# A change to a kernel

A Trainium2 kernel in raw Bass. Each change is traced through the code before it is run; then its result is given, and at the end why.

## The inputs

From the reference program:

~~~python
kernel_name = 'mk_conv_seq_d2_conv_nchw512_0d2925'
_drawn_inputs = setup_inputs
def setup_inputs(seed: int = 0):
    np.random.seed(seed)
    _w = jnp.asarray
    def _rec_inputs():
        import jax
        import jax.numpy as jnp
        _gk = jax.random.key(seed)
        x = 7.22e-05 + 1 * jax.random.normal(jax.random.fold_in(_gk, 1), (4, 512, 64, 64), jnp.float32)
        return x
    x = _rec_inputs()
    def _L0_conv_setup():
        import jax, jax.numpy as jnp
        import numpy as np
        B, C, H, W = (4, 512, 64, 64)
        CI = C // 4
        key = jax.random.key(seed)
        ks = jax.random.split(key, 9)
        s = 1.0 / np.sqrt(C)
        si = 1.0 / np.sqrt(CI)
        return {'x': jax.random.normal(ks[0], (B, C, H, W), dtype=jnp.float32), 'wq': jax.random.uniform(ks[1], (CI, C), jnp.float32, -s, s), 'bq': jax.random.uniform(ks[2], (CI,), jnp.float32, -s, s), 'wk': jax.random.uniform(ks[3], (CI, C), jnp.float32, -s, s), 'bk': jax.random.uniform(ks[4], (CI,), jnp.float32, -s, s), 'wv': jax.random.uniform(ks[5], (CI, C), jnp.float32, -s, s), 'bv': jax.random.uniform(ks[6], (CI,), jnp.float32, -s, s), 'wo': jax.random.uniform(ks[7], (C, CI), jnp.float32, -si, si), 'bo': jax.random.uniform(ks[8], (C,), jnp.float32, -si, si)}
    _L0_conv_all = _L0_conv_setup()
    _L0_conv_in = {k: v for k, v in _L0_conv_all.items() if k in ('wq', 'bq', 'wk', 'bk', 'wv', 'bv', 'wo', 'bo', )}
    del _L0_conv_all
    def _L1_conv_setup():
        import jax, jax.numpy as jnp
        import numpy as np
        CB = 4
        CD = 128
        key = jax.random.key(seed)
        kx, kw = jax.random.split(key)
        x = jax.random.normal(kx, (8, 512, 128, 128), dtype=jnp.float32)
        wc = jax.random.normal(kw, (CB, CD, CD), dtype=jnp.float32) * 0.02
        return {'x': x, 'wc': wc}
    _L1_conv_all = _L1_conv_setup()
    _L1_conv_in = {k: v for k, v in _L1_conv_all.items() if k in ('wc', )}
    del _L1_conv_all
    return {
        "x": x,
        "L0_conv_wq": _L0_conv_in["wq"],
        "L0_conv_bq": _L0_conv_in["bq"],
        "L0_conv_wk": _L0_conv_in["wk"],
        "L0_conv_bk": _L0_conv_in["bk"],
        "L0_conv_wv": _L0_conv_in["wv"],
        "L0_conv_bv": _L0_conv_in["bv"],
        "L0_conv_wo": _L0_conv_in["wo"],
        "L0_conv_bo": _L0_conv_in["bo"],
        "L1_conv_wc": _L1_conv_in["wc"],
    }
def setup_inputs(seed=0):
    import zlib
    import numpy as np
    out = dict(_drawn_inputs(seed))
    spreads = {}
    factors = {'L0_conv_bq': 4.046, 'L0_conv_bk': 8.0, 'L0_conv_bv': 3.607}
    for name, (base, spread) in spreads.items():
        noise = np.random.default_rng([zlib.crc32(name.encode()), seed]).standard_normal(out[name].shape)
        drawn = base * np.exp(spread * noise) if base else spread * noise
        out[name] = jnp.asarray(drawn.astype(out[name].dtype))
    for name, factor in factors.items():
        out[name] = (out[name] * factor).astype(out[name].dtype)
    return out
~~~

## The kernel

This version passes the check below. Parts that the changes do not touch are left out, as marked.

~~~python
import concourse.bass as bass
from concourse import mybir
from contextlib import ExitStack
def attention_conv_kernel(nc: bass.Bass, x: bass.AP, wq: bass.AP, bq: bass.AP, wk: bass.AP,
                          bk: bass.AP, wv: bass.AP, bv: bass.AP, wo: bass.AP, bo: bass.AP,
                          wc: bass.AP, out: bass.AP):
    fp32 = mybir.dt.float32
    fp32r = mybir.dt.float32r
    ALU = mybir.AluOpType
    ACT = mybir.ActivationFunctionType
    AX = mybir.AxisListType
    B, C, H, W = x.shape
    N = H * W
    P = 128
    CT = C // P
    QC = 512
    CHUNKS = N // QC
    PAIRS = N // P // 2
    PT = QC // P
    G = B * CHUNKS
    LAST = PAIRS - 1
# ... lines 22 to 33 left out
    xs_dram = [nc.dram_tensor(f"xs_{part}_scratch", [G, P, CT, QC], fp32, kind="Internal").ap()
# ... lines 35 to 40 left out
    with ctx:
        def sb(name, shape, dt=fp32):
            return ctx.enter_context(nc.sbuf_tensor(name, shape, dt))
        def sem(name):
            return ctx.enter_context(nc.semaphore(name))
# ... lines 46 to 51 left out
        woM_hi = sb("woM_hi", [P, CT, P], fp32r)
        woM_lo = sb("woM_lo", [P, CT, P], fp32r)
# ... lines 54 to 59 left out
        ones = sb("ones", [P, 1])
        ones_r = sb("ones_r", [P, P], fp32r)
        s_sb = sb("s_sb", [P, PAIRS, 2, QC])
# ... lines 63 to 71 left out
        x_last_hi = k_hi[:, 0:CT * QC].rearrange("p (c n) -> p c n", c=CT)
        x_last_lo = k_lo[:, 0:CT * QC].rearrange("p (c n) -> p c n", c=CT)
# ... lines 74 to 81 left out
        stage_lo = sb("stage_lo", [P, QC], fp32r)
        stage_nat = sb("stage_nat", [P, QC])
        even_hi = sb("even_hi", [P, 2, QC], fp32r)
        even_lo = sb("even_lo", [P, 2, QC], fp32r)
        sum_hi, sum_lo = even_hi[:, 0, :], even_lo[:, 0, :]
        odd_hi = sb("odd_hi", [P, QC], fp32r)
        odd_lo = sb("odd_lo", [P, QC], fp32r)
# ... lines 89 to 94 stand in the diff
        sum_sb = sb("sum_sb", [P, QC])
        warm = sb("warm", [P, 1])
        rsum_all = sb("rsum_all", [P, QC])
        nat_sum = rsum_all
        a_hi = sb("a_hi", [P, QC], fp32r)
        a_lo = sb("a_lo", [P, QC], fp32r)
        def bank(name, shape):
            return ctx.enter_context(nc.psum_tensor(name, shape, fp32))
        s_ps = bank("s_ps", [P, 2, 2, QC])
        p_ps = bank("p_ps", [P, 2, QC])
        pv_ps = bank("pv_ps", [P, QC])
        w_ps = bank("w_ps", [P, QC])
# ... lines 107 to 113 stand in the diff
        w_loaded = [sem(f"w_loaded{i}") for i in range(3)]
        b_loaded = sem("b_loaded")
        w2_loaded = sem("w2_loaded")
# ... lines 117 to 122 left out
        x00_loaded = [sem(f"x00_loaded{c}") for c in range(CT)]
        x0_lo_done = sem("x0_lo_done")
        x0_lo_pool = sem("x0_lo_pool")
# ... lines 126 to 132 stand in the diff
        v_loaded = [sem(f"v_loaded{t}") for t in range(CHUNKS)]
        q_spilled = sem("q_spilled")
        k_spilled = sem("k_spilled")
# ... lines 136 to 157 left out
        max_done = sem("max_done")
# ... lines 159 to 171 left out
        pv_done = sem("pv_done")
        total_done = sem("total_done")
        total_hi_done = sem("total_hi_done")
        total_lo_done = sem("total_lo_done")
        sumb_ready = sem("sumb_ready")
# ... lines 177 to 183 stand in the diff
        a_done = sem("a_done")
        a_hi_done = sem("a_hi_done")
        a_lo_done = sem("a_lo_done")
        y_ready = sem("y_ready")
        y_saved = sem("y_saved")
# ... lines 189 to 195 left out
        V_OUT_AT = 5
        K_AT = {7: (0,), 8: (1, 2), 9: (3,)}
# ... lines 198 to 203 stand in the diff
        A_AT = 3
        HALVES = (slice(0, QC // 2), slice(QC // 2, QC))
        DVE_SUBS = (2, 4, 6, 10, 12, 14)
        POOL_SUBS = tuple(p for p in range(PAIRS) if p not in DVE_SUBS)
        XS_AT = 5
        NAT_LAG = 3
        def xy_count(m):
# ... lines 211 to 218 left out
        def _(sp):
            def x_part(n, c):
                return x_v[:, n // CHUNKS, c, (n % CHUNKS) * QC:(n % CHUNKS + 1) * QC]
            def load_first(n):
                sp.dma_start(s_sb[:, 2 * n:2 * n + 2, :, :].rearrange("p a b n -> p (a b) n"),
# ... lines 224 to 238 left out
            def load_q(m):
                sp.wait_ge(q_spilled, 32 * m)
                sp.wait_ge(s_ready, PAIRS * m)
                sp.dma_start(q_hi[:, :].bitcast(fp32), q_dram[0][m]).then_inc(q_loaded, 16)
                sp.dma_start(q_lo[:, :].bitcast(fp32), q_dram[1][m]).then_inc(q_loaded, 16)
            def reload_k(n):
                t = n % CHUNKS
                sp.wait_ge(s_ready, PAIRS * (n - t - 1) + 2 * t + 2)
# ... lines 247 to 249 left out
            def reload_v(n):
                t = n % CHUNKS
                sp.wait_ge(pv_done, PAIRS * (n - t - 1) + 2 * t + 2)
# ... lines 253 to 259 left out
            def spill_m():
                sp.wait_ge(m_split_lo, 1)
                for to, of in zip(m_dram, (M_sb, M_hi.bitcast(fp32), M_lo.bitcast(fp32))):
                    sp.dma_start(to, of).then_inc(m_spilled, 16)
                sp.wait_ge(m_spilled, 16 * 3)
                sp.dma_start(M_nat, m_dram[0]).then_inc(m_loaded, 16)
            def load_split_m():
                sp.wait_ge(y_ready, CT * CHUNKS)
                sp.dma_start(M_hi.bitcast(fp32), m_dram[1]).then_inc(m_loaded, 16)
                sp.dma_start(M_lo.bitcast(fp32), m_dram[2]).then_inc(m_loaded, 16)
            def spill_xs(n):
                sp.wait_ge(xs_edge_lo, XS_EDGE * (n - CHUNKS + 1))
                sp.wait_ge(xs_lo_done, xs_lo_count(n - CHUNKS, CT - 1))
                sp.dma_start(xs_dram[0][n], xs_hi[:, :, :].bitcast(fp32)).then_inc(xs_spilled, 16)
                sp.dma_start(xs_dram[1][n], xs_lo[:, :, :].bitcast(fp32)).then_inc(xs_spilled, 16)
            def load_xs(m, c, project):
# ... lines 276 to 279 left out
                else:
                    sp.wait_ge(y_ready, CT * (m - 1) + c + 1)
# ... lines 282 to 285 left out
                sp.dma_start(xs_hi[:, c, :].bitcast(fp32), xs_dram[0][m, :, c, :]).then_inc(xy_loaded[c], 16)
                sp.dma_start(xs_lo[:, c, :].bitcast(fp32), xs_dram[1][m, :, c, :]).then_inc(xy_loaded[c], 16)
            def load_xk(g, parts):
                n = g + CHUNKS
                if g:
                    sp.wait_ge(vx_ready, n)
                    sp.wait_ge(xs_edge_lo, XS_EDGE * g)
                    if max(parts) >= XS_EDGE:
# ... lines 294 to 299 stand in the diff
                             of).then_inc(y_stored[c], 16)
            def period(g):
                t = g % CHUNKS
                project = g < G - CHUNKS
# ... lines 304 to 311 left out
                for p in range(PAIRS):
                    if g and project and p in XS_IN_AT:
                        for c in XS_IN_AT[p]:
                            load_xs(g - 1, c, project)
                    if not project and p == 0:
                        for c in range(CT):
                            load_xs(g - 1, c, project)
                    if project and p == V_OUT_AT:
                        spill_v(n)
                    if project and p == K_OUT_AT:
                        spill_k(n)
                    if project and p == XS_OUT_AT:
# ... lines 324 to 326 left out
                    if project and p == Q_OUT_AT:
                        spill_q(n)
                    if more and p % 2 and p < LAST and t == CHUNKS - 2:
# ... lines 330 to 332 left out
                    if more and p % 2 == 0 and p and t == CHUNKS - 1:
                        reload_v(g + p // 2)
# ... lines 335 to 346 stand in the diff
                if g:
                    store(g - 1, 0, y_of[0])
# ... lines 349 to 355 left out
            def load_first_part(c):
                sp.dma_start(s_sb[:, c // 2, c % 2, :], x_v[:, 0, c, 0:QC]).then_inc(x00_loaded[c], 16)
# ... lines 358 to 390 left out
        def _(pe):
            for i, to in ((1, w_ps[:, :]), (0, p_ps[:, 0, :]), (2, p_ps[:, 1, :])):
# ... lines 393 to 395 left out
                for c in range(CT):
                    mm = pe.transpose(to[:, c * P:(c + 1) * P], w_nat[:, i, c * P:(c + 1) * P],
                                      ident[:, :])
                mm.then_inc(setup_ps, 1)
            def second_weights(t):
# ... lines 401 to 409 left out
                for i in range(CT):
# ... lines 411 to 414 left out
                    mm = pe.matmul(pv_ps[:, i:i + 1], M_sb[:, i, :], bo_c[:, i:i + 1],
                                   start=False, stop=True)
                mm.then_inc(setup_ps, 1)
            def split_product(o, a_lo, a_hi, b_lo, b_hi, start, stop):
                pe.matmul(o, a_lo, b_hi, start=start, stop=False)
                pe.matmul(o, a_hi, b_lo, start=False, stop=False)
                return pe.matmul(o, a_hi, b_hi, start=False, stop=stop)
# ... lines 422 to 433 left out
            def project_k(c, n, start=False, g=None):
# ... lines 435 to 438 left out
                mm = split_product(w_ps[:, :], wT_lo[:, 1, c, :], wT_hi[:, 1, c, :], xs_lo[:, c, :],
                                   xs_hi[:, c, :], start=(c == 0), stop=(c == CT - 1))
                if c == CT - 1:
                    mm.then_inc(kx_ready, 1)
# ... lines 443 to 449 left out
            def project_v(k, of, to):
                for c in range(CT):
                    mm = pe.matmul(to[:, k * P:(k + 1) * P], of[:, c, k * P:(k + 1) * P], wvT[:, c, :],
                                   start=(c == 0), stop=(c == CT - 1))
                if k == PT - 1:
                    mm.then_inc(vx_ready, 1)
            def scores(p, m):
                for h in range(2):
                    keys = slice((2 * p + h) * P, (2 * p + h + 1) * P)
                    mm = split_product(s_ps[:, p % 2, h, :], k_lo[:, keys], k_hi[:, keys],
                                       q_lo[:, :], q_hi[:, :], start=True, stop=True)
                mm.then_inc(s_ready, 1)
            def values(p, g):
                for i, h in tiles(p):
                    lo, hi = (odd_lo[:, :], odd_hi[:, :]) if p % 2 else (even_lo[:, h, :], even_hi[:, h, :])
                    pe.wait_ge(p_lo_done, TILES * g + i + 1)
                    mm = split_product(pv_ps[:, :], v_lo[:, i, :], v_hi[:, i, :], lo, hi,
                                       start=(i == 0), stop=False)
                if p % 2:
                    pe.wait_ge(expn_done, CHUNKS * g + p // 2 + 1)
                    mm = pe.matmul(pv_ps[:, :], v_nat[:, p // 2, :], odd_nat[:, p // 2 % 2, :], start=False,
                                   stop=(p == LAST))
                mm.then_inc(pv_done, 1)
            def layer2(c, raw, to):
                if raw:
                    pe.matmul(to, M_nat[:, c, :], xs_hi[:, c, :].bitcast(fp32), start=True, stop=False)
                else:
                    split_product(to, M_lo[:, c, :], M_hi[:, c, :], xs_lo[:, c, :], xs_hi[:, c, :],
                                  start=True, stop=False)
                split_product(to, woM_lo[:, c, :], woM_hi[:, c, :], a_lo[:, :], a_hi[:, :],
                              start=False, stop=True).then_inc(y_ready, 1)
            def max_transpose(m):
                pe.wait_ge(max_folded, m + 1)
                for k in range(PT):
                    mm = pe.transpose(maxt_ps[:, k, :], max_sb[:, 0, k * P:(k + 1) * P], ident[:, :])
                mm.then_inc(maxt_ready, 1)
            def broadcast_column(to, column):
                for k in range(PT):
                    mm = pe.matmul(to[:, k * P:(k + 1) * P], column[:, k:k + 1].broadcast_to([P, P]),
                                   ident[:, :], start=True, stop=True)
                return mm
# ... lines 491 to 500 stand in the diff
                layer2(1, False, y_ps[1])
# ... lines 502 to 513 stand in the diff
                n = g + CHUNKS
                y = not first
                for p in range(PAIRS):
                    if project and p == 2:
                        for k in V_AHEAD_SCORES:
                            project_v(k, x_raw, w_ps)
                    if ahead:
                        if p == 0:
                            pe.wait_ge(q_loaded, 32 * (g + 1))
                        if p == 1:
                            if y:
                                pe.wait_ge(rsum_done, g)
                            pe.wait_ge(maxb_saved, g + 1)
                        if p >= 2:
                            pe.wait_ge(max_done, PAIRS * (g + 1) + p - 1)
# ... lines 529 to 531 left out
                    if p:
# ... lines 533 to 540 left out
                        if p == 1 and y:
                            pe.wait_ge(a_done, g)
# ... lines 543 to 548 left out
                    if not project and p == Y_FIRST_AT:
                        pe.wait_ge(xy_loaded[0], xy_count(g - 1))
                        pe.wait_ge(a_lo_done, g)
# ... lines 552 to 566 left out
                if y:
# ... lines 568 to 570 left out
                    pe.wait_ge(a_lo_done, g)
# ... lines 572 to 583 left out
                sum_broadcast(g)
# ... lines 585 to 588 left out
                if ahead:
                    values(LAST, g)
            def layer2_x(m, c):
# ... lines 592 to 600 stand in the diff
                    if p % 2 == 0:
                        pe.wait_ge(v_loaded[p // 2], 48 * (B - 1) + 16)
                    for h in range(2):
                        pe.wait_ge(exp_last_done, p + 2 if p else h + 1)
                        key = (2 * p + h) % PT
                        mm = pe.matmul(pv_ps[:, :], v_raw[p // 2][:, key * P:(key + 1) * P], s_sb[:, p, h, :],
                                       start=(p + h == 0), stop=(p + h == LAST + 1))
                    mm.then_inc(pv_done, 1)
                pe.wait_ge(a_lo_done, g)
                pe.wait_ge(rsum_done, g)
                pe.wait_ge(dve_sub_done, len(DVE_SUBS))
                for c in range(CT):
                    pe.wait_ge(xy_loaded[c], xy_count(g - 1))
# ... lines 614 to 621 stand in the diff
                    else:
                        pe.wait_ge(a_lo_done, g + 1)
                    for c in range(CT):
                        mm = split_product(y_last_ps[c][:, half], woM_lo[:, c, :], woM_hi[:, c, :], a_lo[:, half],
                                           a_hi[:, half], start=False, stop=bool(i))
                        if i:
                            mm.then_inc(y_ready, 1)
            for n in range(CHUNKS):
                if n:
                    pe.wait_ge(k_lo_done, n)
                else:
                    pe.wait_ge(setup_saved, 1)
                for c in range(CT):
                    project_k(c, n, start=(n == 0))
                if n < CHUNKS - 1:
# ... lines 637 to 640 left out
                    for c in range(CT):
                        project_q(c, n, p_ps[:, 0, :], start=(n == 0))
# ... lines 643 to 646 left out
                for k in range(PT):
# ... lines 648 to 651 left out
                if n:
                    pe.wait_ge(k_lo_done, n)
                    for p in (2 * n - 2, 2 * n - 1):
                        if p >= 2:
                            pe.wait_ge(max_done, p - 1)
                        scores(p, 0)
            pe.wait_ge(k_lo_done, CHUNKS)
            for p in (LAST - 1, LAST):
                pe.wait_ge(max_done, p - 1)
# ... lines 661 to 683 left out
        def _(act):
            act.sem_inc(y_saved, START)
            def split_x(c, of):
                act.activation(xs_hi[:, c, :], of[:, c, :], ACT.Copy).then_inc(xs_hi_done, 1)
            def keys(n, to):
                act.wait_ge(kx_ready, n + 1)
                act.activation(to, w_ps[:, :], ACT.Identity, bias=bk_c[:, :]).then_inc(k_hi_done, 1)
            def queries(n, of, to):
                act.wait_ge(xs_used, CT * (n + 1))
                act.activation(to, of, ACT.Identity, bias=bq_c[:, :]).then_inc(q_hi_done, 1)
            def new_values(n, of, to, of_nat, to_nat):
                act.wait_ge(vx_ready, n + 1)
                act.activation(to, of[:, 0:SPLIT * P], ACT.Copy).then_inc(v_hi_done, 1)
                act.activation(to_nat, of_nat, ACT.Copy).then_inc(v_nat_done, 1)
            def save(p, m):
                act.wait_ge(s_ready, PAIRS * m + p + 1)
                act.activation(s_sb[:, p, :, :], s_ps[:, p % 2, :, :], ACT.Copy).then_inc(s_saved, 1)
            def exp_hi(p, g, first):
                if p == 0:
                    act.wait_ge(first_sub_done, g + 1)
                if not first or p >= 2:
                    act.wait_ge(pv_done, PAIRS * g + p - 1)
                if p == 0:
                    if not first:
                        act.wait_ge(sumb_ready, g)
# ... lines 709 to 740 left out
            def split_a(g):
                act.wait_ge(a_done, g + 1)
                act.activation(a_hi[:, :], rsum_all[:, :], ACT.Copy).then_inc(a_hi_done, 1)
# ... lines 744 to 748 left out
            def period(g, first=False, ahead=True, project=True, edge=False, raw=False):
# ... lines 750 to 805 left out
                if y:
                    layer2(CT - 1, g - 1, y_buf[CT - 1], y_ps[CT - 1], not project)
                act.activation(warm[:, :], ones[:, :], ACT.Exp)
            def last_period(g):
                for p in range(PAIRS):
                    if p in DVE_SUBS:
                        act.wait_ge(dve_sub_done, DVE_SUBS.index(p) + 1)
                    elif p:
                        act.wait_ge(sub_done, PAIRS * g + POOL_SUBS.index(p) + 1)
                    if p:
                        act.activation(s_sb[:, p, :, :], s_sb[:, p, :, :], ACT.Exp).then_inc(exp_last_done, 1)
                        continue
                    act.wait_ge(first_sub_done, g + 1)
                    act.activation(s_sb[:, 0, 0, :], s_sb[:, 0, 0, :], ACT.Exp).then_inc(exp_last_done, 1)
                    act.wait_ge(sub_done, PAIRS * g + 1)
                    act.activation(s_sb[:, 0, 1, :], s_sb[:, 0, 1, :], ACT.Exp).then_inc(exp_last_done, 1)
# ... lines 822 to 827 stand in the diff
                x_of = s_sb[:, 2 * n:2 * n + 2, :, :].rearrange("p a b n -> p (a b) n")
                if n == 0:
# ... lines 830 to 834 left out
                if n == 0:
                    queries(0, p_ps[:, 0, :], q_hi[:, :])
                elif n < CHUNKS - 1:
                    if n >= 2:
                        act.wait_ge(q_spilled, 32 * (n - 1))
                    queries(n, p_ps[:, 0, :], stage_hi[:, :])
# ... lines 841 to 849 left out
            save(LAST - 1, 0)
            save(LAST, 0)
            act.wait_ge(q_spilled, 32 * (CHUNKS - 2))
            queries(CHUNKS - 1, p_ps[:, 0, :], stage_hi[:, :])
# ... lines 854 to 860 left out
                period(g, edge=True, raw=True)
            period(G - CHUNKS - 1, raw=True)
# ... lines 863 to 871 stand in the diff
        def _(pool):
            pool.memset(ones[:, :], 1.0).then_inc(consts_ready, 1)
            pool.memset(ones_r[:, :].bitcast(fp32), 1.0).then_inc(consts_ready, 1)
# ... lines 875 to 878 left out
            def split_x(c, n, of):
                pool.wait_ge(xs_hi_done, CT * n + c + 1)
                pool.tensor_tensor(xs_lo[:, c, :], of[:, c, :], xs_hi[:, c, :].bitcast(fp32),
                                   ALU.subtract).then_inc(xs_lo_done, 1)
            def split_a(g):
                pool.wait_ge(a_hi_done, g + 1)
                pool.tensor_tensor(a_lo[:, :], rsum_all[:, :], a_hi[:, :].bitcast(fp32),
                                   ALU.subtract).then_inc(a_lo_done, 1)
            def total(g):
                pool.wait_ge(sums_done, TILES * (g + 1))
                pool.wait_ge(natsum_done, CHUNKS * (g + 1))
                pool.tensor_tensor(sum_sb[:, :], sum_sb[:, :], nat_sum[:, :], ALU.add).then_inc(total_done, 1)
# ... lines 891 to 900 left out
            def last_period(g):
                pool.wait_ge(maxb_saved, g + 1)
                for p in POOL_SUBS:
                    if p == 0:
                        for h, done in ((0, first_sub_done), (1, sub_done)):
                            pool.tensor_tensor(s_sb[:, 0, h, :], s_sb[:, 0, h, :], max_all[:, :],
                                               ALU.subtract).then_inc(done, 1)
# ... lines 908 to 913 left out
            def period(g, first=False, project=True):
                n = g + CHUNKS
                pool.wait_ge(maxb_saved, g + 1)
                for p in range(PAIRS):
                    if p == 0:
                        for h, done in ((0, first_sub_done), (1, sub_done)):
                            pool.tensor_tensor(s_sb[:, 0, h, :], s_sb[:, 0, h, :], max_all[:, :],
                                               ALU.subtract).then_inc(done, 1)
# ... lines 922 to 929 left out
                    if p > NAT_LAG and (p - NAT_LAG) % 2:
                        if p - NAT_LAG == 1 and not first:
                            pool.wait_ge(a_lo_done, g)
                        native_sum(p - NAT_LAG, g)
                native_sum(LAST - 2, g)
                native_sum(LAST, g)
                total(g)
            pool.sem_inc(xs_lo_done, CT)
            for c in range(0, CT, 2):
                pool.wait_ge(xs_hi_done, c + 1)
                pool.tensor_tensor(xs_lo[:, c, :], s_sb[:, c // 2, c % 2, :], xs_hi[:, c, :].bitcast(fp32),
                                   ALU.subtract).then_inc(x0_lo_pool, 1)
            for n in range(1, CHUNKS):
                for c in range(CT):
                    split_x(c, n, s_sb[:, 2 * n:2 * n + 2, :, :].rearrange("p a b n -> p (a b) n"))
            period(0, first=True)
            with pool.Fori(1, G - CHUNKS) as g:
                period(g)
            with pool.Fori(G - CHUNKS, G - 1) as g:
                period(g, project=False)
            last_period(G - 1)
            pool.wait_ge(a_hi_half, 1)
            pool.tensor_tensor(a_lo[:, HALVES[0]], rsum_all[:, HALVES[0]], a_hi[:, HALVES[0]].bitcast(fp32),
                               ALU.subtract).then_inc(a_lo_first, 1)
        @block.vector
        def _(dve):
            dve.wait_ge(consts_ready, 3)
            def first_weights(i, of, step):
                dve.wait_ge(setup_ps, step + 1)
                hi = wT_hi[:, i, :, :].rearrange("p c o -> p (c o)")
                dve.tensor_copy(hi, of).then_inc(setup_hi, 1)
                dve.wait_ge(setup_hi, step + 1)
                dve.tensor_tensor(wT_lo[:, i, :, :].rearrange("p c o -> p (c o)"), of,
                                  hi.bitcast(fp32), ALU.subtract).then_inc(setup_saved, 1)
            def split_x0(c):
                dve.wait_ge(xs_hi_done, c + 1)
                dve.tensor_tensor(xs_lo[:, c, :], s_sb[:, c // 2, c % 2, :], xs_hi[:, c, :].bitcast(fp32),
                                  ALU.subtract).then_inc(x0_lo_done, 1)
            first_weights(1, w_ps[:, :], 0)
            first_weights(0, p_ps[:, 0, :], 1)
# ... lines 970 to 975 left out
            def second_bias():
                dve.wait_ge(w2_loaded, 16 * LOADS2)
                for i in range(CT):
                    add = dve.tensor_tensor(M_sb[:, i, :], M_sb[:, i, :], ident[:, :], ALU.add)
                add.then_inc(m_ready, 1)
# ... lines 981 to 983 left out
                dve.tensor_tensor(M_lo, M_sb, M_hi.bitcast(fp32), ALU.subtract).then_inc(m_split_lo, 1)
            def second_weights(t):
# ... lines 986 to 988 left out
                if t == CT:
                    dve.tensor_copy(y_bias[:, :], pv_ps[:, 0:CT]).then_inc(setup_saved, 1)
                    return
                dve.tensor_copy(woM_hi[:, t, :], pv_ps[:, 0:P]).then_inc(setup_hi, 1)
                dve.wait_ge(setup_hi, 3 + t)
                dve.tensor_tensor(woM_lo[:, t, :], pv_ps[:, 0:P], woM_hi[:, t, :].bitcast(fp32),
                                  ALU.subtract).then_inc(setup_saved, 1)
            def keys(n, hi, lo):
                dve.wait_ge(k_hi_done, n + 1)
                dve.scalar_tensor_tensor(out=lo, in0=w_ps[:, :], scalar=bk_c[:, :], in1=hi.bitcast(fp32),
                                         op0=ALU.add, op1=ALU.subtract).then_inc(k_lo_done, 1)
            def queries(n, of, hi, lo):
                dve.wait_ge(q_hi_done, n + 1)
                dve.scalar_tensor_tensor(out=lo, in0=of, scalar=bq_c[:, :], in1=hi.bitcast(fp32),
                                         op0=ALU.add, op1=ALU.subtract).then_inc(q_lo_done, 1)
# ... lines 1004 to 1008 left out
            def running_max(p, m, y_of=None):
                dve.wait_ge(s_saved, PAIRS * m + p + 1)
                if p == 0:
                    if y_of is not None:
                        dve.wait_ge(y_stored[1], 16 * y_of)
                    dve.tensor_copy(max_sb[:, :, :], s_ps[:, 0, :, :]).then_inc(max_done, 1)
                else:
                    dve.wait_ge(max_done, PAIRS * m + p)
                    dve.tensor_tensor(max_sb[:, :, :], s_ps[:, p % 2, :, :], max_sb[:, :, :], ALU.max)\
                       .then_inc(max_done, 1)
            def fold_max(m):
                dve.wait_ge(max_done, PAIRS * (m + 1))
# ... lines 1021 to 1030 left out
            def running_sum(i, g):
                if i == 0:
                    dve.tensor_copy(sum_sb[:, :], p_ps[:, 0, :]).then_inc(sums_done, 1)
                else:
                    dve.wait_ge(sums_done, TILES * g + i)
                    dve.tensor_tensor(sum_sb[:, :], p_ps[:, i % 2, :], sum_sb[:, :], ALU.add)\
                       .then_inc(sums_done, 1)
            def sum_high(g):
                dve.wait_ge(total_done, g + 1)
                dve.wait_ge(pv_done, PAIRS * g + LAST)
                dve.tensor_copy(sum_hi, sum_sb[:, :]).then_inc(total_hi_done, 1)
            def sum_low(g):
                dve.wait_ge(total_hi_done, g + 1)
                dve.tensor_tensor(sum_lo, sum_sb[:, :], sum_hi.bitcast(fp32), ALU.subtract)\
                   .then_inc(total_lo_done, 1)
            def split_edge(c, g):
                dve.wait_ge(xs_hi_done, CT * (g + CHUNKS + 1) + c + 1)
                dve.tensor_tensor(xs_lo[:, c, :], x_raw[:, c, :], xs_hi[:, c, :].bitcast(fp32),
                                  ALU.subtract).then_inc(xs_edge_lo, 1)
# ... lines 1050 to 1068 stand in the diff
                for p in range(PAIRS):
# ... lines 1070 to 1080 stand in the diff
                   .then_inc(dve_sub_done, 1)
            def period(g, first=False, ahead=True, project=True, edge=False):
                n = g + CHUNKS
                for p in range(PAIRS):
                    if p and ahead:
                        running_max(p - 1, g + 1, None if first else g - 1)
                    if project and p - 1 == V_OUT_AT:
                        new_values(n, w_ps, stage_hi[:, 0:SPLIT * P], stage_lo[:, 0:SPLIT * P])
                    if project and p - 1 == K_OUT_AT:
                        keys(n, stage_hi[:, :], stage_lo[:, :])
                    if project and p - 1 == Q_OUT_AT:
                        queries(n, w_ps[:, :], stage_hi[:, :], stage_lo[:, :])
                    for i, h in tiles(p):
                        rest_of_split(p, i, h, g)
                        running_sum(i, g)
# ... lines 1096 to 1111 stand in the diff
                if n == 0:
                    queries(0, p_ps[:, 0, :], q_hi[:, :], q_lo[:, :])
                elif n < CHUNKS - 1:
                    queries(n, p_ps[:, 0, :], stage_hi[:, :], stage_lo[:, :])
                part = slice(SPLIT * n, SPLIT * (n + 1))
                new_values(n, p_ps[:, 1, :], v_hi[:, part, :].rearrange("p a c -> p (a c)"),
# ... lines 1118 to 1125 left out
            running_max(LAST - 1, 0)
            running_max(LAST, 0)
            fold_max(0)
            max_columns(0)
            queries(CHUNKS - 1, p_ps[:, 0, :], stage_hi[:, :], stage_lo[:, :])
# ... lines 1131 to 1133 left out
            with dve.Fori(1, G - CHUNKS - 1) as g:
                period(g, edge=True)
            period(G - CHUNKS - 1)
# ... lines 1137 to 1148 stand in the diff
            dve.tensor_tensor(a_lo[:, HALVES[1]], rsum_all[:, HALVES[1]], a_hi[:, HALVES[1]].bitcast(fp32),
                              ALU.subtract)\
               .then_inc(a_lo_done, 1)
_INS = ["x", "L0_conv_wq", "L0_conv_bq", "L0_conv_wk", "L0_conv_bk", "L0_conv_wv", "L0_conv_bv",
        "L0_conv_wo", "L0_conv_bo", "L1_conv_wc"]
def kernel(**inputs):
    import numpy as _np
    import concourse.bacc as _bacc
# ... lines 1157 to 1170 left out
~~~

## The check

Each version is built for the chip and then run in the instruction-level simulator with its race detector on. The run must end, and the outputs must be finite and agree with the reference within bounds. A version can fail by a data race, a semaphore race, a deadlock, NaN or inf, wrong values, a read of memory that it has not written, or a refusal by the build. The simulator fills memory that was never written with NaN and refuses most reads of bytes that still belong to an earlier tile.

## Change 1, to the kernel above

~~~diff
--- before.py
+++ after.py
@@ -89,6 +89,7 @@
         odd_nat = sb("odd_nat", [P, 2, QC])
         max_sb = sb("max_sb", [P, 2, QC])
         max_col = sb("max_col", [P, PT])
+        rsum_col = sb("rsum_col", [P, PT])
         max_all = sb("max_all", [P, QC])
         y_buf = [stage_nat[:, :], max_sb[:, 1, :], stage_hi[:, :].bitcast(fp32), stage_lo[:, :].bitcast(fp32)]
         y_buf_tail = [x_raw[:, 0, :], x_raw[:, 1, :], y_buf[2], y_buf[3]]
@@ -107,7 +108,9 @@
         y_ps = [w_ps[:, :], p_ps[:, 0, :], p_ps[:, 1, :], w_ps[:, :]]
         y2_ps = [s_ps[:, 1, 0, :], s_ps[:, 1, 1, :], s_ps[:, 1, 0, :], s_ps[:, 1, 1, :]]
         y_last_ps = [s_ps[:, 0, 0, :], s_ps[:, 0, 1, :], w_ps[:, :], p_ps[:, 1, :]]
-        sum_last_ps = p_ps[:, 0, :]
+        sumc_ps = s_ps[:, 0, 0, 0:PT]
+        sumc_last_ps = p_ps[:, 0, 0:PT]
+        rsum_last_ps = p_ps[:, 0, :]
         maxt_ps = s_ps[:, 0, 1, :].rearrange("p (k j) -> p k j", k=PT)
         sumb_ps = s_ps[:, 1, 0, :]
         maxb_ps = s_ps[:, 1, 1, :]
@@ -126,7 +129,7 @@
         x0_loaded = [sem(f"x0_loaded{n}") for n in range(CHUNKS)]
         xk_loaded = [sem(f"xk_loaded{c}") for c in range(CT)]
         xy_loaded = [sem(f"xy_loaded{c}") for c in range(CT)]
-        x_last_loaded = sem("x_last_loaded")
+        x_last_loaded = [sem(f"x_last_loaded{i}") for i in range(2)]
         y_stored = [sem(f"y_stored{c}") for c in range(CT)]
         q_loaded = sem("q_loaded")
         k_loaded = [sem(f"k_loaded{t}") for t in range(CHUNKS)]
@@ -177,7 +180,8 @@
         rsum_done = sem("rsum_done")
         exp_last_done = sem("exp_last_done")
         sum_last_done = sem("sum_last_done")
-        rsum_half = sem("rsum_half")
+        sumc_ready = sem("sumc_ready")
+        rcol_done = sem("rcol_done")
         a_half = sem("a_half")
         a_hi_half = sem("a_hi_half")
         a_lo_first = sem("a_lo_first")
@@ -198,6 +202,7 @@
         K_OUT_AT = 9
         Q_AT = {11: (0,), 12: (1, 2), 13: (3,)}
         Q_OUT_AT = 13
+        COLUMNS_FROM = G - CHUNKS
         XS_OUT_AT = 9
         Y_FIRST_AT = 10
         XS_IN_AT = {12: (0,), 13: (1, 2), 14: (3,)}
@@ -294,6 +299,11 @@
                         sp.wait_ge(xs_lo_done, xs_lo_count(g - 1, max(parts)))
                 for c in parts:
                     sp.dma_start(x_raw[:, c, :], x_part(n, c)).then_inc(xk_loaded[c], 16)
+            def load_x_last(i):
+                parts = slice(2 * i, 2 * i + 2)
+                for of, to in zip(xs_dram, (x_last_hi, x_last_lo)):
+                    sp.dma_start(to[:, parts, :].bitcast(fp32), of[G - 1][:, parts, :])\
+                      .then_inc(x_last_loaded[i], 16)
             def store(m, c, of):
                 sp.wait_ge(y_saved, START + CT * m + c + 1)
                 sp.dma_start(out_v[:, m // CHUNKS, c, (m % CHUNKS) * QC:(m % CHUNKS + 1) * QC],
@@ -335,12 +345,13 @@
                 if g == G - 2:
                     sp.wait_ge(s_ready, PAIRS * G)
                     for k in range(CHUNKS // 2):
+                        if k == 1:
+                            load_x_last(0)
                         sp.dma_start(v_raw[k], vn_dram[G - CHUNKS + k]).then_inc(v_loaded[k], 16)
-                    for of, to in zip(xs_dram, (x_last_hi, x_last_lo)):
-                        sp.dma_start(to.bitcast(fp32), of[G - 1]).then_inc(x_last_loaded, 16)
                 if g == G - 1:
                     for k in range(CHUNKS // 2, CHUNKS):
                         sp.dma_start(v_raw[k], vn_dram[G - CHUNKS + k]).then_inc(v_loaded[k], 16)
+                    load_x_last(1)
                 y_of = y_buf if g < G - CHUNKS else y_buf_tail
                 if g < G - CHUNKS - 1:
                     load_xk(g + 1, range(XS_EDGE, CT))
@@ -491,10 +502,27 @@
             def max_broadcast(m):
                 pe.wait_ge(maxcol_done, m + 1)
                 broadcast_column(maxb_ps, max_col).then_inc(maxb_ready, 1)
-            def sum_broadcast(g, to=sumb_ps):
+            def sum_broadcast(g):
                 pe.wait_ge(total_lo_done, g + 1)
-                pe.matmul(to, ones_r[:, :], sum_lo, start=True, stop=False)
-                pe.matmul(to, ones_r[:, :], sum_hi, start=False, stop=True).then_inc(sumb_ready, 1)
+                pe.matmul(sumb_ps, ones_r[:, :], sum_lo, start=True, stop=False)
+                pe.matmul(sumb_ps, ones_r[:, :], sum_hi, start=False, stop=True).then_inc(sumb_ready, 1)
+            def sum_columns(g):
+                pe.wait_ge(total_done, g + 1)
+                pe.wait_ge(max_done, PAIRS * (g + 1) + LAST)
+                for k in range(PT):
+                    mm = pe.matmul(sumc_ps[:, k:k + 1], sum_sb[:, k * P:(k + 1) * P], ones[:, :],
+                                   start=True, stop=True)
+                mm.then_inc(sumc_ready, 1)
+            def last_sum_columns():
+                pe.wait_ge(sum_last_done, PAIRS)
+                for k in range(PT):
+                    for h in range(2):
+                        mm = pe.matmul(sumc_last_ps[:, k:k + 1], max_sb[:, h, k * P:(k + 1) * P], ones[:, :],
+                                       start=(h == 0), stop=(h == 1))
+                mm.then_inc(sumc_ready, 1)
+            def reciprocal_broadcast(g, to):
+                pe.wait_ge(rcol_done, g + 1 - COLUMNS_FROM)
+                broadcast_column(to, rsum_col).then_inc(sumb_ready, 1)
             def last_image_edge(g):
                 pe.wait_ge(xy_loaded[1], xy_count(g - 1))
                 pe.wait_ge(sums_done, TILES * (g + 1) - 1)
@@ -502,12 +530,13 @@
                 pe.wait_ge(xy_loaded[2], xy_count(g - 1))
                 pe.wait_ge(sums_done, TILES * (g + 1))
                 layer2(2, False, y_ps[2])
+                sum_columns(g)
                 max_transpose(g + 1)
                 pe.wait_ge(xy_loaded[3], xy_count(g - 1))
                 pe.wait_ge(y_saved, START + CT * (g - 1) + 1)
                 layer2(3, False, y_ps[3])
                 max_broadcast(g + 1)
-                sum_broadcast(g)
+                reciprocal_broadcast(g, sumb_ps)
                 values(LAST, g)
             def period(g, first=False, ahead=True, project=True, new_k=None, new_v=None, raw=False,
                        new_m=False):
@@ -592,9 +621,9 @@
                 split_product(y_last_ps[c], M_lo[:, c, :], M_hi[:, c, :], x_last_lo[:, c, :],
                               x_last_hi[:, c, :], start=True, stop=False)
             def last_period(g):
-                pe.wait_ge(x_last_loaded, 32)
+                pe.wait_ge(x_last_loaded[0], 32)
                 pe.wait_ge(y_saved, START + CT * (g - 1))
-                for c in range(CT):
+                for c in range(2):
                     layer2_x(g, c)
                 pe.wait_ge(a_done, g)
                 for p in range(PAIRS):
@@ -614,8 +643,13 @@
                     if c >= 2:
                         pe.wait_ge(y_saved, START + CT * (g - 1) + c - 1)
                     layer2(c, False, y2_ps[c])
+                    if c == 0:
+                        last_sum_columns()
                     if c == 1:
-                        sum_broadcast(g, sum_last_ps)
+                        reciprocal_broadcast(g, rsum_last_ps)
+                        pe.wait_ge(x_last_loaded[1], 32)
+                        layer2_x(g, 2)
+                        layer2_x(g, 3)
                 for i, half in enumerate(HALVES):
                     if i == 0:
                         pe.wait_ge(a_lo_first, 1)
@@ -822,6 +856,10 @@
                     split_a(g - 1)
                 for c in range(CT):
                     layer2(c, g - 1, y_buf_tail[c], y2_ps[c], True)
+                    if c in (1, 2):
+                        act.wait_ge(a_half, c)
+                        act.activation(a_hi[:, HALVES[c - 1]], rsum_all[:, HALVES[c - 1]], ACT.Copy)\
+                           .then_inc(a_hi_half, 1)
             act.wait_ge(consts_ready, 1)
             act.activation(warm[:, :], ones[:, :], ACT.Exp)
             for n in range(CHUNKS):
@@ -863,9 +901,6 @@
             with act.Fori(G - CHUNKS, G - 1) as g:
                 period(g, project=False)
             last_period(G - 1)
-            for i, half in enumerate(HALVES):
-                act.wait_ge(a_half, i + 1)
-                act.activation(a_hi[:, half], rsum_all[:, half], ACT.Copy).then_inc(a_hi_half, 1)
             for c in range(CT):
                 layer2(c, G - 1, y_last[:, c, :], y_last_ps[c])
         @block.gpsimd
@@ -1050,19 +1085,24 @@
             def reciprocal(g, of):
                 dve.wait_ge(sumb_ready, g + 1)
                 dve.reciprocal(rsum_all[:, :], of).then_inc(rsum_done, 1)
+            def reciprocal_columns(g, of):
+                dve.wait_ge(sumc_ready, g + 1 - COLUMNS_FROM)
+                dve.reciprocal(rsum_col[:, :], of).then_inc(rcol_done, 1)
+            def reciprocal_copy(g, of):
+                dve.wait_ge(sumb_ready, g + 1)
+                dve.tensor_copy(rsum_all[:, :], of).then_inc(rsum_done, 1)
             def normalise(g, first):
                 dve.wait_ge(rsum_done, g + 1)
                 dve.wait_ge(pv_done, PAIRS * (g + 1))
                 dve.tensor_tensor(rsum_all[:, :], pv_ps[:, :], rsum_all[:, :], ALU.mult).then_inc(a_done, 1)
             def sum_pair(p):
                 dve.wait_ge(exp_last_done, p + 2)
-                for h in range(2):
-                    if p + h == 0:
-                        dve.tensor_copy(sum_last_ps, s_sb[:, 0, 0, :]).then_inc(sum_last_done, 1)
-                    else:
-                        dve.wait_ge(sum_last_done, 2 * p + h)
-                        dve.tensor_tensor(sum_last_ps, s_sb[:, p, h, :], sum_last_ps, ALU.add)\
-                           .then_inc(sum_last_done, 1)
+                if p == 0:
+                    dve.tensor_copy(p_ps[:, :, :], s_sb[:, 0, :, :]).then_inc(sum_last_done, 1)
+                    return
+                dve.wait_ge(sum_last_done, p)
+                to = max_sb if p == LAST else p_ps
+                dve.tensor_tensor(to[:, :, :], s_sb[:, p, :, :], p_ps[:, :, :], ALU.add).then_inc(sum_last_done, 1)
             def last_period(g):
                 dve.wait_ge(maxb_saved, g + 1)
                 dve.wait_ge(y_saved, START + CT * (g - 1))
@@ -1070,11 +1110,7 @@
                     if p + 2 in DVE_SUBS:
                         subtract(p + 2)
                     sum_pair(p)
-                dve.wait_ge(sum_last_done, 2 * PAIRS)
-                dve.tensor_copy(sum_hi, sum_last_ps).then_inc(total_hi_done, 1)
-                dve.wait_ge(total_hi_done, g + 1)
-                dve.tensor_tensor(sum_lo, sum_last_ps, sum_hi.bitcast(fp32), ALU.subtract)\
-                   .then_inc(total_lo_done, 1)
+                reciprocal_columns(g, sumc_last_ps)
             def subtract(p):
                 dve.tensor_tensor(s_sb[:, p, :, :], s_sb[:, p, :, :],
                                   maxb_ps[:, None, :].broadcast_to([P, 2, QC]), ALU.subtract)\
@@ -1096,16 +1132,23 @@
                 if ahead:
                     running_max(LAST, g + 1)
                     fold_max(g + 1)
-                sum_high(g)
+                if project:
+                    sum_high(g)
+                else:
+                    reciprocal_columns(g, sumc_ps)
                 if ahead:
                     max_columns(g + 1)
-                sum_low(g)
+                if project:
+                    sum_low(g)
                 if edge:
                     for c in range(XS_EDGE):
                         split_edge(c, g)
                 if not first:
                     dve.wait_ge(a_lo_done, g)
-                reciprocal(g, sumb_ps)
+                if project:
+                    reciprocal(g, sumb_ps)
+                else:
+                    reciprocal_copy(g, sumb_ps)
                 normalise(g, first)
             for n in range(CHUNKS):
                 keys(n, k_hi[:, n * QC:(n + 1) * QC], k_lo[:, n * QC:(n + 1) * QC])
@@ -1137,12 +1180,11 @@
             with dve.Fori(G - CHUNKS, G - 1) as g:
                 period(g, project=False)
             last_period(G - 1)
-            dve.wait_ge(sumb_ready, G)
+            dve.wait_ge(a_lo_done, G - 1)
+            reciprocal_copy(G - 1, rsum_last_ps)
+            dve.wait_ge(rsum_done, G)
             dve.wait_ge(pv_done, PAIRS * G)
-            dve.wait_ge(a_lo_done, G - 1)
-            for i, half in enumerate(HALVES):
-                dve.reciprocal(rsum_all[:, half], sum_last_ps[:, half]).then_inc(rsum_half, 1)
-                dve.wait_ge(rsum_half, i + 1)
+            for half in HALVES:
                 dve.tensor_tensor(rsum_all[:, half], pv_ps[:, half], rsum_all[:, half], ALU.mult)\
                    .then_inc(a_half, 1)
             dve.wait_ge(a_hi_half, 2)
~~~

### Trace

1. The diff, hunk by hunk.
   - New SBUF `rsum_col` [P, 4].
   - `sumc_ps` is the start of `s_ps[:, 0, 0]`. `sumc_last_ps` and `rsum_last_ps` lie in `p_ps[:, 0]`.
   - `x_last_loaded` becomes two semaphores. `rsum_half` goes; `sumc_ready` and `rcol_done` come. `COLUMNS_FROM` = 32 - 8 = 24.
   - SP: `load_x_last(0)` sits between two `v_raw` loads, `load_x_last(1)` in period 31.
   - PE: `sum_columns`, `last_sum_columns` and `reciprocal_broadcast` are new. `last_image_edge` and `last_period` use them, and `layer2_x` for c = 2, 3 moves after `layer2(1)`.
   - ACT: the two writes of `a_hi` halves move from after `last_period` into its `layer2` loop.
   - DVE: column reciprocal and copy; `sum_pair` works on both `p_ps` banks and ends in `max_sb`; the tail copies, then multiplies by halves.

2. Columns in periods 24 to 30: does `sumc_ps` hit a bank in use? `sum_columns` waits for `max_done` at `PAIRS * (g + 1) + LAST`. `running_max(14, g + 1)` makes that count, and it waited for `s_saved`, so ACT and DVE are both finished with pair 14 in `s_ps[:, 0]`. The next writer, `scores(0, g + 2)`, follows `reciprocal_broadcast` on PE, which waits for `rcol_done`. `maxt_ps` is another bank. Closed by `rcol_done`.

3. Counts: g = 24 waits for 1, g = 27 for 4, g = 30 for 7, the last period for 8. Each period adds one to `sumc_ready` and one to `rcol_done`. They agree.

4. Does removing `sum_high` and `sum_low` drop an order? `sum_sb` is now read by PE, and DVE overwrites it at `running_sum(0, g + 1)`, after `reciprocal_columns` waited for `sumc_ready`. `nat_sum` (`rsum_all`) was read by Pool before `total_done`, which PE passes before it raises `sumc_ready`. `sumb_ready` is still raised once a period, as ACT's `exp_hi(0)` needs. `rsum_col` is rewritten only after DVE has waited for `sumb_ready`. These orders survive. DVE previously reached `max_columns` only after `total_done` as well, so placing `sum_columns` ahead of `max_transpose` adds no visible cycle.

5. Operands: `sum_sb[:, k*P:(k+1)*P]` against `ones` [P, 1] gives one column of 128 query sums. Both are fp32, and `ones` is written by Pool's first memset. In `last_sum_columns` each column's pair of matmuls is consecutive; the next `start=True` clears bits, not data, as the Trainium skill's PSUM page says. Values are sound.

6. `sum_pair`: p = 0 waits for `exp_last_done` 2 and copies two banks. p = 7 waits for `sum_last_done` 7. p = 15 writes `max_sb` and makes 16, which is the `PAIRS` that PE awaits. Each op has one PSUM input. Are the banks free? DVE first waits for `y_saved` at START + 120, so `y_ps[1]` and `y_ps[2]` are evacuated. `max_sb` was last read by `max_transpose(31)`, whose result DVE awaited in `max_columns`. Closed.

7. `layer2_x(g, 3)` into `p_ps[:, 1]` comes after PE waited for `sum_last_done` 16, so DVE's reads are over. `rsum_last_ps` is overwritten after `rcol_done` 8. Each `x_last_loaded` semaphore receives two DMAs, 32 in all, and all score reads of `k_hi` ended at `s_ready` 16*G. In order.

8. ACT's moved writes. The new loop is `layer2(c, g - 1, y_buf_tail[c], y2_ps[c], True)`, then for c = 1, 2: `act.wait_ge(a_half, c)` and a write of `a_hi[:, HALVES[c - 1]]`. Is everyone finished with the old `a_hi` of block 30? The PE loop runs `layer2(c, False, y2_ps[c])` for c = 0 to 3, and each calls `split_product(to, woM_lo[:, c, :], woM_hi[:, c, :], a_lo[:, :], a_hi[:, :], ...)` over all 512 columns. So `layer2(2)` and `layer2(3)` still read block 30's `a_hi`.

9. PE order with numbers, g = 31: `layer2(0)`; `last_sum_columns`; `layer2(1)`; `reciprocal_broadcast` raises `sumb_ready` to 32; `layer2_x(2)`; `layer2_x(3)`; then `layer2(2)` behind `y_saved` START + 121, and `layer2(3)` behind `y_saved` START + 122. The save of c = 1 makes START + 122, so `layer2(3)` can only start after ACT's `layer2(1)` save.

10. Does `a_half` carry the missing order? DVE raises it after `a_lo_done` 31, `sumb_ready` 32, `rsum_done` 32 and `pv_done` 512. The latest PE event among these is `reciprocal_broadcast`, ahead of `layer2(2)` and `layer2(3)`. Hence `a_half` = 1 says nothing of either.

11. Could ACT's left-out `layer2` body hold a wait that helps? At c = 1 it cannot require PE's `layer2(3)`, since that product itself waits for the c = 1 save. After that save ACT has only `wait_ge(a_half, 1)` before it writes `a_hi[:, 0:256]`. PE's `layer2(3)` read of `a_hi[:, 0:256]` is therefore unordered with the write, whatever the hidden body says. The second write, after c = 2, likewise has no printed wait for the completion of `layer2(3)`.

12. The removed placement had an order: the two writes stood after `last_period`, hence after the c = 3 evacuation, which needs the last of these products finished. The move loses it.

13. Pool follows: after `a_hi_half` 1 it writes `a_lo[:, HALVES[0]]`, while `layer2(3)` may still read block 30's `a_lo`. This is a second unordered pair from the same cause. Engines keep separate streams and synchronise through semaphores, per the Trainium skill's architecture overview, so queue positions on ACT and PE cannot supply the order.

14. Is a hang met earlier? PE's waits for `y_saved` START + 121 and 122 are met by ACT's saves of c = 0 and 1, which precede its waits for `a_half`. `a_half` 2 needs only DVE. The loop progresses.

15. Weighing: steps 2 to 7 close. The missing order of step 11 holds on every schedule; whether block 30's output also goes wrong depends on timing. The detector is expected to report ACT's write of `a_hi` against PE's `layer2` read in the last period, before any comparison of values.

Verdict before the run: it fails with a data race (chance of passing: 4 in 100).

### Result

The version failed with a data race.

~~~text
RaceCondition: Single-core race (core 0)
WRITE(a_hi) without proper synchronization with prior op READ(a_hi) which is PE instruction #7956, but this WRITE is only synchronized with PE instructions through #7938.
Prior Instruction I-7151 :  PE Matmult out=[dt.float32@s_ps_set+1536:[[2048, 128], [1, 512]]] in=[dt.float32r@a_hi_set:[[512, 128], [1, 512]], dt.float32r@woM_hi_set+384:[[512, 128], [1, 128]]] start_tensor_calc=False stop_tensor_calc=True tile_size=(128, 128) tile_position=(0, 0)  update:S[y_ready]++1
Current Instruction I-8912 : ACT Activation wait:S[a_half]>=1 out=[dt.float32r@a_hi_set:[[512, 128], [1, 256]]] in=[dt.float32@rsum_all_set:[[512, 128], [1, 256]], 0, 1, 0] func=ActivationFunctionType.Copy  update:S[a_hi_half]++1
~~~

## Trying a fix

Step 11 found it: ACT's `a_hi` write, instruction I-8912 on `a_half` 1, is synchronised with PE only through #7938, while block 30's `layer2(3)` read is #7956. ACT needs that product's `y_ready`, 124; waiting there also orders step 13's `a_lo` write.

~~~diff
--- before.py
+++ after.py
@@ -858,4 +858,5 @@
                     layer2(c, g - 1, y_buf_tail[c], y2_ps[c], True)
                     if c in (1, 2):
+                        act.wait_ge(y_ready, CT * g)
                         act.wait_ge(a_half, c)
                         act.activation(a_hi[:, HALVES[c - 1]], rsum_all[:, HALVES[c - 1]], ACT.Copy)\
~~~

With g = 31 the wait asks for 124, which `layer2(3)` of block 30 makes as PE's last read of the old `a_hi` and `a_lo`. Pool and DVE inherit the order through `a_hi_half`. The risk is a deadlock, but `layer2(3)` needs `y_saved` only through the c = 1 save, which ACT makes before this wait. Later `y_ready` increments follow on PE. A fault hidden in left-out lines remains possible but seems unlikely. Chance of passing: 88 in 100.

The patched version passed the check.

The pass confirms that `act.wait_ge(y_ready, CT * g)` removes the race and brings no deadlock; the patched version was not run on a chip. It cures the fault with the one order needed, and the repeat of the wait at c = 2 adds none. Each copy keeps its moved place, the first ahead of ACT's save of c = 2 and the second ahead of its save of c = 3. The try's argument against a deadlock rests on the raise of `y_saved` in ACT's `layer2`, whose body is left out. By the printed waits, the same wait on DVE before it raises `a_half` would also serve; it was not run.

## Why change 1 failed

The rule, from the message and from the architecture page of the Trainium skill, is that a write needs an order by semaphores, direct or through other engines, after another engine's earlier read of the same bytes. Before the change, the place of both copies behind the whole ACT `last_period`, hence behind the c = 3 evacuation, gave it. A chip could be harmed: block 31's values could enter block 30's product, depending on timing (not run).

The trace in hindsight. The trace's verdict was right, and steps 8 to 11 decided it. Step 6 has one slip, "Each op has one PSUM input": the p = 0 copy reads `s_sb[:, 0, :, :]` and has none, which changes nothing.

Step 12 rests on the left-out body of ACT's `layer2` for its wait on `y_ready`, and step 2 on the left-out call of `scores`. Step 2 also misnames the next writer for g = 30: there is no block 32, and the next write to `s_ps[:, 0, 0, :]` is `layer2_x(31, 0)` through `y_last_ps[0]`. That likewise follows `reciprocal_broadcast` on PE, so the conclusion stands.

The second pair, step 13's Pool write of `a_lo`, is real by the printed lines but is not named by the message. DVE's write of `a_lo[:, HALVES[1]]` behind `a_hi_half` 2, which step 13 leaves out, was unordered with `layer2(3)` in the same way. The patched version keeps both writes and orders them through `a_hi_half`, which ACT now raises only after `layer2(3)`. The pass also settles the column sums, the merged `sum_pair` and the split `x_last_loaded` for the simulator.

To carry over. When a buffer write is moved earlier on its engine, find the last read of the old contents on each other engine, and check that some wait ahead of the write, directly or through a chain of waits, can be met only after that read has completed.
